# A change to a kernel

A Trainium2 kernel in raw Bass. Each change is traced through the code before it is run; then its result is given, and at the end why.

## The inputs

From the reference program:

~~~python
kernel_name = 'mk_macaron_d1_jaxref_r8_9ac9f4'
~~~

The reference program's inputs, by name, type and shape:

~~~text
L0_attn_hidden_states: float32 [4, 256, 512]
L0_attn_in_proj_w: float32 [18560, 512]
L0_attn_conv_w: float32 [10240, 1, 4]
L0_attn_conv_b: float32 [10240]
L0_attn_dt_bias: float32 [128]
L0_attn_D: float32 [128]
L0_attn_norm_w: float32 [8192]
L0_attn_out_proj_w: float32 [512, 8192]
L0_ffn_base_W: float32 [512, 512]
L0_ffn_router_W: float32 [8, 512]
L0_ffn_lora_A: float32 [8, 512, 16]
L0_ffn_lora_B: float32 [8, 16, 512]
~~~

## The kernel

This version passes the check below. Parts that the changes do not touch are left out, as marked.

~~~python
from contextlib import ExitStack
import concourse.bass as bass
from concourse import mybir
F32 = mybir.dt.float32
F32R = mybir.dt.float32r
ALU = mybir.AluOpType
ACT = mybir.ActivationFunctionType
AX = mybir.AxisListType
P = 128
BATCH, SEQ, HID = 4, 256, 512
TOK = BATCH * SEQ
TT = TOK // P
KT = HID // P
NH, HD = 128, 64
NG = 8
GH = NH // NG
CH = P
TAPS = 4
INTER = NH * HD
XT = INTER // NG // P
WPG = 2 + 2 * XT
HALF = 512
HB = HALF // SEQ
STEPS = 2 * XT
UNITS = 4 + STEPS
OUTS = 16
SUMS = STEPS - 2
QUAD = XT // 2
PAIR = SEQ + CH
NE, RANK = 8, 16
LORA = NE * RANK
# ... lines 32 to 38 stand in the diff
    def sb(name, shape, dt=F32):
        return ctx.enter_context(nc.sbuf_tensor(name, shape, dt))
    m.ident = sb("ident", [P, P])
    m.ones = sb("ones", [P, 1])
    m.res = sb("res", [P, TT, HID])
    m.gacc = sb("gacc", [P, TT, HID])
    m.h_hi = sb("h_hi", [P, KT, TOK], F32R)
    m.h_lo = sb("h_lo", [P, KT, TOK], F32R)
    m.yg_hi = sb("yg_hi", [P, QUAD, 2, HALF], F32R)
    m.yg_lo = sb("yg_lo", [P, QUAD, 2, HALF], F32R)
    m.ncs = sb("ncs", [P, TT, NH])
    m.dtt = sb("dtt", [P, TT, NH])
    m.stat = sb("stat", [P, TT, 6])
    m.mv = sb("mv", [P, TT, 2])
    m.bank = [ctx.enter_context(nc.psum_tensor(f"bank{i}", [P, HALF], F32)) for i in range(8)]
class LayerNorm:
    NAMES = ["stats", "mv", "eps", "sqrt", "rstd", "nmr", "xn", "xt", "hhi", "hlo"]
# ... lines 56 to 62 left out
    def variances(self, dve, i):
# ... lines 64 to 69 left out
        nc.vector.tensor_scalar(self.rstd[:, first:end], m.mv[:, first:end, 1], LN_EPS, None,
                                ALU.add).then_inc(s["eps"], 1)
    def root(self, act, i):
        act.wait_ge(self.s["eps"], i + 1)
        r = self.rstd[:, slice(*self.batches[i])]
        self.nc.scalar.activation(r, r, ACT.Sqrt).then_inc(self.s["sqrt"], 1)
    def scales(self, dve, i):
        nc, s = self.nc, self.s
        at = slice(*self.batches[i])
        dve.wait_ge(s["sqrt"], i + 1)
        nc.vector.reciprocal(self.rstd[:, at], self.rstd[:, at]).then_inc(s["rstd"], 1)
        dve.wait_ge(s["rstd"], i + 1)
        nc.vector.scalar_tensor_tensor(self.nmr[:, at], self.m.mv[:, at, 0], -1.0, self.rstd[:, at],
                                       ALU.mult, ALU.mult).then_inc(s["nmr"], 1)
    def normalise(self, act, t):
        batch = [first <= t < end for first, end in self.batches].index(True)
        act.wait_ge(self.s["nmr"], batch + 1)
        if t >= 4:
            act.wait_ge(self.s["xt"], t - 3)
        self.nc.scalar.activation(self.xn[:, t % 4, :], self.m.res[:, t, :], ACT.Identity,
                                  scale=self.rstd[:, t:t + 1], bias=self.nmr[:, t:t + 1]).then_inc(self.s["xn"], 1)
    def transpose(self, pe, t):
# ... lines 92 to 94 left out
        for k in range(KT):
            last = self.nc.tensor.transpose(self.m.bank[t % 2][:, k * P:(k + 1) * P],
                                            self.xn[:, t % 4, k * P:(k + 1) * P], self.m.ident[:, :])
        last.then_inc(self.s["xt"], 1)
    def round(self, act, t):
        act.wait_ge(self.s["xt"], t + 1)
# ... lines 101 to 109 left out
def three_pass(nc, out, w_hi, w_lo, x_hi, x_lo, first, last):
    nc.tensor.matmul(out, w_hi, x_hi, start=first, stop=False)
    nc.tensor.matmul(out, w_hi, x_lo, start=False, stop=False)
    return nc.tensor.matmul(out, w_lo, x_hi, start=False, stop=last)
def semaphores(nc, ctx, prefix, names):
    return {n: ctx.enter_context(nc.semaphore(f"{prefix}_{n}")) for n in names}
def ffn_phase(nc, m, tag, x_dram, out_dram, base_wt, router_wt, lora_a, lora_b, dt_of=None, ln=None):
    with ExitStack() as ctx:
        def sb(name, shape, dt=F32):
            return ctx.enter_context(nc.sbuf_tensor(f"{tag}_{name}", shape, dt))
        s = semaphores(nc, ctx, tag, [
            "router_in", "a_in", "base_in", "lb_in", "const", "masks", "ra_hi", "ra_lo", "b_hi", "b_lo", "b_lo2",
# ... lines 122 to 147 left out
        MID_BANK, LT_BANK, WT_BANK = m.bank[2], m.bank[3], m.bank[5]
# ... lines 149 to 172 left out
        def _(pool):
            if x_dram is not None:
                nc.gpsimd.memset(m.ident[:, :], 0.0).then_inc(s["const"], 1)
                nc.gpsimd.memset(m.ones[:, :], 1.0).then_inc(s["const"], 1)
                pool.wait_ge(s["const"], 2)
                nc.gpsimd.affine_select(out=m.ident[:, :], in_=m.ident[:, :], compare_op=ALU.not_equal, fill=1.0,
                                        base=0, pattern=[[-1, P]], channel_multiplier=1).then_inc(s["masks"], 1)
            nc.gpsimd.iota(order[:, :, :], pattern=[[0, 4], [-1, NE]], base=NE, channel_multiplier=0,
# ... lines 181 to 197 left out
        def _(act):
# ... lines 199 to 201 left out
            def exponentials(h):
                act.wait_ge(s["lsub"], h + 1)
                nc.scalar.activation(prob[:, h, :, :], prob[:, h, :, :], ACT.Exp).then_inc(s["lexp"], 1)
# ... lines 205 to 239 left out
            if dt_of is not None:
# ... lines 241 to 259 left out
                act.wait_ge(d.ip.s["const"], 1 + 2)
# ... lines 261 to 265 left out
        def _(dve):
# ... lines 267 to 271 left out
            def route(h):
                pr, pk, ke, o1 = (a[:, h, :, :] for a in (prob, pick, key, one1))
                def over(k):
                    return col[:, h, k, :].unsqueeze(2).to_broadcast([P, 4, NE])
                dve.wait_ge(s["ltt"], h + 1)
                both = LT_BANK[:, 0:8 * NE].rearrange("p (t a e) -> p t a e", t=4, a=2)
                then(nc.vector.tensor_copy(pk, both[:, :, 0, :]))
                then(nc.vector.tensor_tensor(logit[:, h, :, :], pk, both[:, :, 1, :], ALU.add))
# ... lines 280 to 282 left out
                then(nc.vector.tensor_reduce(col[:, h, 1, :], pr, AX.X, ALU.add))
                then(nc.vector.reciprocal(col[:, h, 1, :], col[:, h, 1, :]))
                then(nc.vector.tensor_tensor(pr, pr, over(1), ALU.mult))
                then(nc.vector.tensor_reduce(col[:, h, 0, :], pr, AX.X, ALU.max))
                then(nc.vector.tensor_tensor(ke, pr, over(0), ALU.is_equal))
                then(nc.vector.tensor_tensor(ke, ke, order[:, :, :], ALU.mult))
                then(nc.vector.tensor_reduce(col[:, h, 1, :], ke, AX.X, ALU.max))
                then(nc.vector.tensor_tensor(o1, ke, over(1), ALU.is_equal))
                then(nc.vector.scalar_tensor_tensor(pk, o1, -2.0, pr, ALU.mult, ALU.add))
                then(nc.vector.tensor_reduce(col[:, h, 2, :], pk, AX.X, ALU.max))
                then(nc.vector.tensor_tensor(ke, pk, over(2), ALU.is_equal))
                then(nc.vector.tensor_tensor(ke, ke, order[:, :, :], ALU.mult))
                then(nc.vector.tensor_reduce(col[:, h, 3, :], ke, AX.X, ALU.max))
                then(nc.vector.tensor_tensor(pk, ke, over(3), ALU.is_equal))
                then(nc.vector.tensor_tensor(pk, pk, o1, ALU.add))
                then(nc.vector.tensor_tensor(col[:, h, 0, :], col[:, h, 0, :], col[:, h, 2, :], ALU.add))
                then(nc.vector.reciprocal(col[:, h, 0, :], col[:, h, 0, :]))
                then(nc.vector.tensor_tensor(pk, pk, pr, ALU.mult))
                then(nc.vector.scalar_tensor_tensor(pk, pk, 2.0, over(0), ALU.mult, ALU.mult))
                nc.vector.tensor_copy(wide[:, h, :, :].rearrange("p t (e r) -> p t e r", e=NE),
                                      pk.unsqueeze(3).to_broadcast([P, 4, NE, RANK])).then_inc(s["wide"], 1)
            def weigh_mid(h):
# ... lines 305 to 307 left out
                nc.vector.tensor_tensor(mw[:, h, :], mw[:, h, :], WT_BANK[:, :], ALU.mult).then_inc(s["midw"], 1)
# ... lines 309 to 311 left out
            def finish(t):
                dve.wait_ge(s["out"], t + 1)
                nc.vector.scalar_tensor_tensor(m.res[:, t, :], OUT_BANK[t][:, :], 0.5, m.res[:, t, :],
                                               ALU.mult, ALU.add).then_inc(s["res"], 1)
# ... lines 316 to 391 left out
            if dt_of is not None:
# ... lines 393 to 401 left out
                start_at_one(dve, [d.ip.s["const"], d.ip.s["tap"], d.ip.s["evac"]])
# ... lines 403 to 409 left out
        def _(pe):
            def logits(h):
# ... lines 412 to 415 left out
                at = slice(h * HALF, (h + 1) * HALF)
                for k in range(KT):
                    nc.tensor.matmul(LT_BANK[0:2 * NE, :], r_both[:, k, :], m.h_hi[:, k, at], start=k == 0, stop=False)
                for k in range(KT):
                    last = nc.tensor.matmul(LT_BANK[0:NE, :], r_both[:, k, 0:NE], m.h_lo[:, k, at],
                                            start=False, stop=k == KT - 1)
                last.then_inc(s["lt"], 1)
            def lora_a_products(h):
# ... lines 424 to 426 left out
                at = slice(h * HALF, (h + 1) * HALF)
                for k in range(KT):
                    last = three_pass(nc, MID_BANK[:, :], a_hi[:, k, :], a_lo[:, k, :],
                                      m.h_hi[:, k, at], m.h_lo[:, k, at], k == 0, k == KT - 1)
                last.then_inc(s["mid"], 1)
            def transpose_logits(h):
                pe.wait_ge(s["lt_sb"], h + 1)
                for t in range(4):
                    last = nc.tensor.transpose(LT_BANK[:, t * 2 * NE:(t + 1) * 2 * NE], lt[:, h, t * P:(t + 1) * P],
                                               m.ident[0:2 * NE, 0:2 * NE])
                last.then_inc(s["ltt"], 1)
            def transpose_weights(h):
# ... lines 439 to 441 left out
                for t in range(4):
                    last = nc.tensor.transpose(WT_BANK[:, t * P:(t + 1) * P], wide[:, h, t, :], m.ident[:, :])
                last.then_inc(s["wt"], 1)
            def base(t):
# ... lines 446 to 454 left out
                at = slice(t * P, (t + 1) * P)
                for k in range(KT):
                    three_pass(nc, OUT_BANK[t][:, :], m.h_hi[:, k, at], m.h_lo[:, k, at],
                               base_hi[:, k, :], base_lo[:, k, :], k == 0, False)
            def lora_b_products(t):
                h, at = t // 4, slice(t % 4 * P, (t % 4 + 1) * P)
                pe.wait_ge(s["b_lo"], 3)
                pe.wait_ge(s["mw_lo"], h + 1)
                three_pass(nc, OUT_BANK[t][:, :], mw_hi[:, h, at], mw_lo[:, h, at],
# ... lines 464 to 480 left out
            for t in range(3):
                base(t)
            transpose_weights(0)
            base(3)
# ... lines 485 to 490 left out
            base(4)
            base(5)
            transpose_weights(1)
            base(6)
            for t in range(4, 7):
                lora_b_products(t)
            base(7)
# ... lines 498 to 501 left out
            if dt_of is not None:
# ... lines 503 to 506 left out
                start_at_one(pe, [d.ip.s["proj"]])
# ... lines 508 to 512 left out
class DtPart:
    def __init__(self, nc, ctx, m, tag, xn, w_dt, dt_bias, ncs_dram, ip):
        def sb(name, shape, dt=F32):
            return ctx.enter_context(nc.sbuf_tensor(f"dt_{name}", shape, dt))
# ... lines 517 to 525 left out
        self.ones = sb("ones", [P, CH])
# ... lines 527 to 540 left out
    def gpsimd(self, pool):
        nc, s = self.nc, self.s
        nc.gpsimd.iota(self.rank[:, :], pattern=[[0, 1]], base=1, channel_multiplier=1,
# ... lines 544 to 548 left out
        start_at_one(pool, [self.ip.s["wlo"]])
# ... lines 550 to 557 left out
    def project(self, pe, h):
# ... lines 559 to 561 left out
        at = slice(h * HALF, (h + 1) * HALF)
        for k in range(KT):
            last = three_pass(nc, m.bank[3 - h][:, :], self.w_hi[:, k, :], self.w_lo[:, k, :],
                              m.h_hi[:, k, at], m.h_lo[:, k, at], k == 0, k == KT - 1)
        last.then_inc(s["dt"], 1)
    def exp_on_act(self, act, h):
# ... lines 568 to 576 left out
        nc.scalar.activation(self.e[:, h, :], self.a[:, h, :], ACT.Exp, scale=-1.0).then_inc(s["e"], 1)
# ... lines 578 to 580 left out
    def log1p_rest_on_dve(self, dve, h):
# ... lines 582 to 584 left out
        nc.vector.tensor_scalar(u, e, 1.0, None, ALU.add).then_inc(s["one"], 1)
# ... lines 586 to 589 left out
    def sums_on_dve(self, dve, h):
# ... lines 591 to 594 left out
        nc.vector.tensor_tensor(dt, ln1p, rest, ALU.add).then_inc(s["soft"], 1)
# ... lines 596 to 599 left out
        for t in range(4):
            at = slice(t * CH, (t + 1) * CH)
            nc.vector.tensor_tensor_scan(u[:, at], self.ones[:, :], dt[:, at], 0.0,
                                           ALU.mult, ALU.add).then_inc(s["clip"], 1)
        dve.wait_ge(s["clip"], 5 * h + 5)
        for t in range(4):
            at = slice(t * CH, (t + 1) * CH)
            if t % 2 == 0:
                nc.vector.tensor_scalar(ncs[:, at], u[:, at], u[:, (t + 1) * CH - 1:(t + 1) * CH], self.rank[:, 0:1],
                                        ALU.subtract, ALU.mult).then_inc(s["cs"], 1)
            else:
                nc.vector.tensor_scalar(ncs[:, at], u[:, at], self.rank[:, 0:1], None, ALU.mult).then_inc(s["cs"], 1)
    def transpose_rows(self, pe, h):
        nc, m, s = self.nc, self.m, self.s
        pe.wait_ge(s["cs"], 4 * h + 4)
        for src, bank in ((self.ncs, 4), (self.dt, 6)):
            for t in range(4):
                last = nc.tensor.transpose(m.bank[bank + h][:, t * NH:(t + 1) * NH],
                                           src[:, h, t * P:(t + 1) * P], m.ident[:, :])
            last.then_inc(s["tr"], 1)
# ... lines 620 to 631 left out
    st = u - 4
    return 2 + 2 * (st // 2), st % 2, 2 + st // 2
def w_freed(eng, s, g, w):
# ... lines 635 to 637 left out
    if p == -3:
        eng.wait_ge(s["gate"], 1 + STEPS * g - 2)
    elif p == -2:
        eng.wait_ge(s["proj"], 1 + UNITS * g)
    elif p == -1:
        eng.wait_ge(s["gate"], 1 + STEPS * g)
    elif p < 2:
        eng.wait_ge(s["proj"], 1 + UNITS * g + p + 3)
    elif p % 2 == 0:
        eng.wait_ge(s["proj"], 1 + UNITS * g + 4 + p)
    else:
        eng.wait_ge(s["gate"], 1 + STEPS * g + p - 1)
def start_at_one(eng, sems):
    for sem in sems:
        eng.sem_inc(sem, 1)
class InProj:
    def __init__(self, nc, ctx, m, w_in, conv_w, conv_b, d_skip):
        def sb(name, shape, dt=F32):
            return ctx.enter_context(nc.sbuf_tensor(f"mx_{name}", shape, dt))
        self.nc, self.m, self.w_in, self.conv_w, self.conv_b, self.d_skip = nc, m, w_in, conv_w, conv_b, d_skip
        self.s = semaphores(nc, ctx, "mx", [
# ... lines 659 to 665 stand in the diff
        self.w_lo = sb("w_lo", [P, 3, KT, P], F32R)
        self.cw_raw = sb("cw_raw", [P, 2 + XT, TAPS])
        self.cb_raw = sb("cb_raw", [P, 2 + XT])
        self.d_raw = sb("d_raw", [P, XT])
        self.cw = sb("cw", [P, 2 + XT, TAPS])
        self.cb = sb("cb", [P, 2 + XT])
        self.acc = sb("acc", [P, 4, HB, SEQ])
    def load_w(self, sp, g, w):
        if not (first(g) and w < 3):
            sp.wait_ge(self.s["wlo"], 1 + WPG * g + w - 2)
        sp.dma_start(self.w_raw[:, w % 3, :, :], self.w_in[g, w, :, :, :]).then_inc(self.raw_in[w % 3], 16)
    def load_constants(self, sp, g):
        s = self.s
        if not first(g):
            sp.wait_ge(s["const"], 1 + 5 * g)
        sp.dma_start(self.cw_raw[:, :, :], self.conv_w[g, :, :, :]).then_inc(s["const_in"], 16)
        sp.dma_start(self.cb_raw[:, :], self.conv_b[g, :, :]).then_inc(s["const_in"], 16)
        for hd in range(2):
            sp.dma_start(self.d_raw[hd * HD:(hd + 1) * HD, :],
                         self.d_skip[g, hd, :].partition_broadcast(HD)).then_inc(s["const_in"], 16)
# ... lines 686 to 690 left out
    def remainder_w(self, pool, g, w):
        pool.wait_ge(self.s["whi"], 1 + WPG * g + w + 1)
        self.nc.gpsimd.tensor_tensor(self.w_lo[:, w % 3, :, :], self.w_raw[:, w % 3, :, :],
                                     self.w_hi[:, w % 3, :, :].bitcast(F32), ALU.subtract).then_inc(self.s["wlo"], 1)
    def project(self, pe, g, u):
        nc, m, s = self.nc, self.m, self.s
        w, hf, _ = unit_of(u)
        pe.wait_ge(s["wlo"], 1 + WPG * g + w + 1)
        if not (first(g) and u < 2):
            pe.wait_ge(s["tap"], 1 + (TAPS - 1) * (UNITS * g + u - 1))
        at = slice(hf * HALF, (hf + 1) * HALF)
        for k in range(KT):
            last = three_pass(nc, m.bank[u % 2][:, :], self.w_hi[:, w % 3, k, :], self.w_lo[:, w % 3, k, :],
                              m.h_hi[:, k, at], m.h_lo[:, k, at], k == 0, k == KT - 1)
        last.then_inc(s["proj"], 1)
    def conv_constants(self, dve, g):
        nc, s = self.nc, self.s
        dve.wait_ge(s["const_in"], 64 * g + 64)
        dve.wait_ge(s["evac"], 1 + UNITS * g)
        dve.wait_ge(s["tap"], 1 + (TAPS - 1) * UNITS * g)
        nc.vector.tensor_scalar(self.cw[:, :, :], self.cw_raw[:, :, :], 0.5, None, ALU.mult).then_inc(s["const"], 1)
        nc.vector.tensor_scalar(self.cb[:, :], self.cb_raw[:, :], 0.5, None, ALU.mult).then_inc(s["const"], 1)
        dve.wait_ge(s["const"], 1 + 5 * g + 2)
    def evacuate(self, act, g, u):
        s = self.s
        _, _, c = unit_of(u)
        act.wait_ge(s["proj"], 1 + UNITS * g + u + 1)
# ... lines 718 to 720 left out
        elif u < 8:
            act.wait_ge(s["cb"], 1 + 2 * g + (u - 4) // 2 + 1)
        else:
            act.wait_ge(s["ysb"], 1 + STEPS * g + u - 7)
        self.nc.scalar.activation(self.acc[:, u % 4, :, :],
                                  self.m.bank[u % 2][:, :].rearrange("p (b t) -> p b t", b=HB),
                                  ACT.Identity, bias=self.cb[:, c:c + 1],
                                  scale=self.cw[:, c, TAPS - 1:TAPS]).then_inc(s["evac"], 1)
    def tap(self, dve, g, u, k):
# ... lines 730 to 735 left out
        src = self.m.bank[u % 2][:, :].rearrange("p (b t) -> p b t", b=HB)
        dst = self.acc[:, u % 4, :, k:SEQ]
        self.nc.vector.scalar_tensor_tensor(dst, src[:, :, 0:SEQ - k], self.cw[:, c, TAPS - 1 - k:TAPS - k], dst,
                                            ALU.mult, ALU.add).then_inc(s["tap"], 1)
    def taps(self, dve, g, u):
        for k in range(1, TAPS):
            self.tap(dve, g, u, k)
def mixer_phase(nc, m, ip, norm_w, w_out, ncs_dram, next_ln):
    with ExitStack() as ctx:
        def sb(name, shape, dt=F32):
            return ctx.enter_context(nc.sbuf_tensor(f"mx_{name}", shape, dt))
        s, acc, d_raw, w_hi, w_lo = ip.s, ip.acc, ip.d_raw, ip.w_hi, ip.w_lo
        wo_in = [ctx.enter_context(nc.semaphore(f"mx_wo_in{i}")) for i in range(2)]
        cs_in = [ctx.enter_context(nc.semaphore(f"mx_cs_in{i}")) for i in range(2)]
        wo_raw = sb("wo_raw", [P, 2, HID])
        wo_hi = sb("wo_hi", [P, QUAD, HID], F32R)
        wo_lo = sb("wo_lo", [P, QUAD, HID], F32R)
        nw = sb("nw", [P, XT])
        dh = sb("dh", [P, XT])
        gdt = sb("gdt", [P, TT, GH])
        gncs = sb("gncs", [P, TT, GH])
# ... lines 757 to 765 stand in the diff
        ssum = sb("ssum", [P, 2, HALF])
        rms = sb("rms", [P, 2, 4])
        B_UNIT, C_UNIT = 0, 1
        next_ln.xn = csb[:, :, :, :].rearrange("p i h n -> p (i h) n")
        G_BANK, T_BANK, Y_BANK, O_BANK = m.bank[2], m.bank[3], m.bank[4:6], m.bank[6:8]
        def step_slot_freed(eng, sem, g, st):
            if not (first(g) and st == 0):
                eng.wait_ge(sem, 1 + STEPS * g + st - 1)
        def loop_groups(eng, group):
            with eng.Fori(0, NG - 1) as g:
                group(g, True)
            group(NG - 1, False)
        block = ctx.enter_context(nc.Block())
        @block.sync
        def _(sp):
            def load_wo(g, j):
                sp.wait_ge(s["wolo"], 1 + XT * g + max(j - 1, 0))
                sp.dma_start(wo_raw[:, j % 2, :], w_out[g, j, :, :]).then_inc(wo_in[j % 2], 16)
            def load_cs(g, st):
                step_slot_freed(sp, s["decay"], g, st)
                src = ncs_dram[g, st // 2, :, st % 2, :].partition_broadcast(P)
                sp.dma_start(csb[:, st % 2, :, :], src).then_inc(cs_in[st % 2], 16)
            def load_norm_w(g):
                sp.wait_ge(s["wolo"], 1 + XT * g)
                sp.dma_start(nw[:, :], norm_w[g, :, :]).then_inc(s["nw_in"], 16)
# ... lines 791 to 798 left out
            def group(g, more):
                for st in range(STEPS):
                    if st + 5 < WPG:
                        ip.load_w(sp, g, st + 5)
                    elif more:
                        ip.load_w(sp, g + 1, st + 5 - WPG)
                    if st + 2 < STEPS:
                        load_cs(g, st + 2)
                    elif more:
                        load_cs(g + 1, st + 2 - STEPS)
                    if st % 2 == 1 and (st + 1) // 2 < XT:
                        load_wo(g, (st + 1) // 2)
                    if st == 10 and more:
                        ip.load_constants(sp, g + 1)
                if more:
                    load_late(g + 1)
# ... lines 815 to 834 stand in the diff
                i = st % 2
                nc.gpsimd.tensor_tensor(y[:, i, :], y[:, i, :], sg[:, i, :], ALU.mult).then_inc(s["yg"], 1)
            def split_y(g, st):
                i = st % 2
                pool.wait_ge(s["yhi"], 1 + STEPS * g + st + 1)
                nc.gpsimd.tensor_tensor(m.yg_lo[:, st // 2 % QUAD, i, :], y[:, i, :],
                                        m.yg_hi[:, st // 2 % QUAD, i, :].bitcast(F32),
                                        ALU.subtract).then_inc(s["ylo"], 1)
            def sum_squares(g, st):
                i = st % 2
                pool.wait_ge(s["sq"], 1 + STEPS * g + st + 1)
# ... lines 846 to 861 stand in the diff
                        ip.remainder_w(pool, g + 1, st + 4 - WPG)
                    if st >= 1:
                        split_y(g, st - 1)
                    if st >= 3:
                        sum_squares(g, st - 1)
                if more:
                    ip.remainder_w(pool, g + 1, 3)
            loop_groups(pool, group)
        @block.scalar
        def _(act):
            start_at_one(act, [s["th"], s["tg"], s["decay"], s["sq"], s["yhi"], s["wohi"],
                               s["gcopy"], s["root"]])
            def split_wo(g, j):
                act.wait_ge(wo_in[j % 2], 16 * (XT // 2 * g + j // 2 + 1))
                if j == 0:
                    act.wait_ge(s["nw_in"], 16 * g + 16)
                act.wait_ge(s["out"], 1 + OUTS * g + (8 if j >= QUAD else 0))
                nc.scalar.activation(wo_hi[:, j % QUAD, :], wo_raw[:, j % 2, :], ACT.Copy,
                                     scale=nw[:, j:j + 1]).then_inc(s["wohi"], 1)
            def evacuate(g, u):
                ip.evacuate(act, g, u)
            def tanh_conv(g, u):
                act.wait_ge(s["tap"], 1 + (TAPS - 1) * (UNITS * g + u + 1))
                act.wait_ge(s["conv"], 1 + UNITS * g + max(u - 1, 0))
                nc.scalar.activation(th[:, u % 2, :], acc[:, u % 4, :, :].rearrange("p b t -> p (b t)"),
# ... lines 887 to 906 stand in the diff
                act.wait_ge(s["gate"], 1 + STEPS * g + st + 1)
                act.wait_ge(s["yg"], 1 + STEPS * g + max(st - 1, 0))
                nc.scalar.activation(sg[:, st % 2, :], G_BANK[:, :], ACT.Tanh, scale=0.5).then_inc(s["tg"], 1)
            def round_y(g, st):
                q, i = st // 8, st % 2
                act.wait_ge(s["yg"], 1 + STEPS * g + st + 1)
                act.wait_ge(s["out"], 1 + OUTS * g + (4 * (i + 1) if q else 0))
                nc.scalar.activation(m.yg_hi[:, st // 2 % QUAD, i, :], y[:, i, :], ACT.Copy).then_inc(s["yhi"], 1)
            def square(g, st):
                i = st % 2
                if st < 2:
                    act.wait_ge(s["ss"], 1 + 2 * g)
                else:
                    act.wait_ge(s["ssum"], 1 + SUMS * g + max(st - 3, 0))
                nc.scalar.activation(ssum[:, i, :] if st < 2 else sq[:, i, :], y[:, i, :],
                                     ACT.Square).then_inc(s["sq"], 1)
            def keep_quad(g, hf, tiles):
                for t in tiles:
                    n = 4 * hf + t
                    act.wait_ge(s["out"], 1 + OUTS * g + n + 1)
                    act.wait_ge(s["outsb"], 1 + 8 * g)
                    nc.scalar.activation(m.gacc[:, n, :], O_BANK[n % 2][:, :], ACT.Copy).then_inc(s["gcopy"], 1)
            def root(g, hf):
                act.wait_ge(s["ms"], 1 + 2 * g + hf + 1)
                nc.scalar.activation(rms[:, hf, :], rms[:, hf, :], ACT.Sqrt).then_inc(s["root"], 1)
            act.wait_ge(s["const"], 1 + 3)
# ... lines 933 to 943 left out
            def group(g, more):
                for st in range(STEPS):
# ... lines 946 to 948 left out
                    if not here and more:
                        act.wait_ge(s["const"], 1 + 5 * (g + 1) + 3)
# ... lines 951 to 954 left out
                    elif more:
# ... lines 956 to 987 left out
                    tanh_conv(g + 1, 2)
                    evacuate(g + 1, 3)
                root(g, 1)
                if not more:
                    next_ln.root(act, 0)
                    for t in range(4):
                        next_ln.normalise(act, t)
                    for t in range(4):
                        next_ln.round(act, t)
                    next_ln.root(act, 1)
                if more:
                    ip.round_w(act, g + 1, 3)
                    tanh_conv(g + 1, 3)
                    evacuate(g + 1, 4)
                    tanh_conv(g + 1, 4)
            loop_groups(act, group)
# ... lines 1004 to 1010 stand in the diff
                dve.wait_ge(s["th"], 1 + UNITS * g + u + 1)
                a = acc[:, u % 4, :, :].rearrange("p b t -> p (b t)")
                nc.vector.scalar_tensor_tensor(a, th[:, u % 2, :], 1.0, a, ALU.add, ALU.mult).then_inc(s["conv"], 1)
            def keep_bc(g, hf):
                dve.wait_ge(s["cb"], 1 + 2 * g + hf + 1)
# ... lines 1016 to 1037 stand in the diff
                dve.wait_ge(s["y"], 1 + STEPS * g + max(st - 1, 0))
                nc.vector.tensor_tensor(
                    xd[:, i, :, :, :], T_BANK[:, :].rearrange("p (t h c) -> p t h c", h=2, c=HD),
                    gdt[:, 4 * hf:4 * hf + 4, 2 * j:2 * j + 2].unsqueeze(3).to_broadcast([P, 4, 2, HD]),
                    ALU.mult).then_inc(s["xd"], 1)
            def skip_y(g, st):
                i, j = st % 2, st // 2
                dve.wait_ge(s["y"], 1 + STEPS * g + st + 1)
                dve.wait_ge(s["sq"], 1 + STEPS * g + max(st - 1, 0))
                dve.wait_ge(s["ylo"], 1 + STEPS * g + max(st - 1, 0))
                x = acc[:, st % 4, :, :].rearrange("p b t -> p (b t)")
                nc.vector.scalar_tensor_tensor(y[:, i, :], x, dh[:, j:j + 1], Y_BANK[i][:, :],
                                               ALU.mult, ALU.add).then_inc(s["ysb"], 1)
            def silu_gate(g, st):
                dve.wait_ge(s["tg"], 1 + STEPS * g + st + 1)
                a = sg[:, st % 2, :]
                nc.vector.scalar_tensor_tensor(a, a, 1.0, G_BANK[:, :], ALU.add, ALU.mult).then_inc(s["sg"], 1)
            def split_wo(g, j):
                dve.wait_ge(s["wohi"], 1 + XT * g + j + 1)
                nc.vector.scalar_tensor_tensor(wo_lo[:, j % QUAD, :], wo_raw[:, j % 2, :], nw[:, j:j + 1],
                                               wo_hi[:, j % QUAD, :].bitcast(F32),
                                               ALU.mult, ALU.subtract).then_inc(s["wolo"], 1)
            def mean_square(g, hf):
                dve.wait_ge(s["ss"], 1 + 2 * g + hf + 1)
                dve.wait_ge(s["outsb"], 1 + 8 * g)
                nc.vector.tensor_scalar(rms[:, hf, :], T_BANK[:, 4 * hf:4 * hf + 4], 1.0 / (XT * P), RMS_EPS,
                                        ALU.mult, ALU.add).then_inc(s["ms"], 1)
            def inverse(g, hf):
                dve.wait_ge(s["root"], 1 + 2 * g + hf + 1)
                nc.vector.reciprocal(rms[:, hf, :], rms[:, hf, :]).then_inc(s["inv"], 1)
                dve.wait_ge(s["inv"], 1 + 2 * g + hf + 1)
            def add_quads(g, n):
                dve.wait_ge(s["gcopy"], 1 + 8 * g + 8)
                dve.wait_ge(s["out"], 1 + OUTS * g + 8 + n + 1)
                nc.vector.tensor_tensor(m.gacc[:, n, :], O_BANK[n % 2][:, :], m.gacc[:, n, :],
                                        ALU.add).then_inc(s["gsum"], 1)
            def add_group(g, n):
                dve.wait_ge(s["gsum"], 1 + 8 * g + n + 1)
                nc.vector.scalar_tensor_tensor(m.res[:, n, :], m.gacc[:, n, :], rms[:, n // 4, n % 4:n % 4 + 1],
                                               m.res[:, n, :], ALU.mult, ALU.add).then_inc(s["outsb"], 1)
            def decay_constants(g):
                dve.wait_ge(s["decay"], 1 + STEPS * g)
                nc.vector.tensor_copy(gncs[:, :, :], m.ncs[:, :, bass.ds(g * GH, GH)]).then_inc(s["const"], 1)
            def head_constants(g):
                dve.wait_ge(s["xd"], 1 + STEPS * g)
                dve.wait_ge(s["ysb"], 1 + STEPS * g)
                nc.vector.tensor_scalar(dh[:, :], d_raw[:, :], 0.5, None, ALU.mult).then_inc(s["const"], 1)
                nc.vector.tensor_scalar(gdt[:, :, :], m.dtt[:, :, bass.ds(g * GH, GH)], 0.5, None,
                                        ALU.mult).then_inc(s["const"], 1)
                dve.wait_ge(s["const"], 1 + 5 * g + 5)
            decay_constants(0)
# ... lines 1089 to 1101 stand in the diff
                for st in range(STEPS):
                    if st >= 1:
                        skip_y(g, st - 1)
                    silu_conv(g, st + 4)
                    if st == 1:
                        keep_bc(g, 1)
                    make_mix(g, st)
                    scale_x(g, st)
                    here = st + 1 < STEPS
# ... lines 1111 to 1120 stand in the diff
                        split_wo(g, st // 2 - 1)
                    elif st == 7:
                        split_wo(g, 3)
                    elif st in (11, 13, 15):
                        split_wo(g, (st - 3) // 2)
                    if here or more:
                        ip.tap(dve, gn, un, 3)
                    silu_gate(g, st)
                    if st == STEPS - 2 and more:
                        ip.conv_constants(dve, g + 1)
                        decay_constants(g + 1)
                split_wo(g, 7)
                skip_y(g, STEPS - 1)
                if more:
                    silu_conv(g + 1, 0)
                    head_constants(g + 1)
                mean_square(g, 0)
# ... lines 1138 to 1155 left out
                if not more:
                    for n in range(4):
                        dve.wait_ge(s["outsb"], 1 + 8 * g + n + 1)
# ... lines 1159 to 1171 left out
                if not more:
                    for n in (4, 5):
                        dve.wait_ge(s["outsb"], 1 + 8 * g + n + 1)
# ... lines 1175 to 1180 left out
                if not more:
                    dve.wait_ge(s["outsb"], 1 + 8 * g + 7)
# ... lines 1183 to 1188 left out
            loop_groups(dve, group)
        @block.tensor
        def _(pe):
            start_at_one(pe, [s["gate"], s["xt"], s["y"], s["cb"], s["out"], s["ss"]])
            def b_dot_c(g, hf):
                pe.wait_ge(s["conv"], 1 + UNITS * g + 2 * hf + 2)
                if hf == 0:
                    pe.wait_ge(s["ysb"], 1 + STEPS * g)
                else:
                    pe.wait_ge(s["outsb"], 1 + 8 * g)
                banks = Y_BANK if hf == 0 else O_BANK
                for b in range(HB):
                    bb, cc = acc[:, 2 * hf + B_UNIT, b, :], acc[:, 2 * hf + C_UNIT, b, :]
                    nc.tensor.matmul(banks[b][:, 0:SEQ], bb[:, 0:CH], cc, start=True, stop=True)
                    last = nc.tensor.matmul(banks[b][:, SEQ:PAIR], bb[:, CH:SEQ], cc[:, CH:SEQ],
                                            start=True, stop=True)
                last.then_inc(s["cb"], 1)
            def transpose_x(g, st):
                pe.wait_ge(s["conv"], 1 + UNITS * g + st + 5)
                if st == 0:
                    pe.wait_ge(s["ms"], 1 + 2 * g)
                pe.wait_ge(s["xd"], 1 + STEPS * g + st)
                for t in range(2 * HB):
                    last = nc.tensor.transpose(T_BANK[:, t * P:(t + 1) * P],
                                               acc[:, st % 4, t // 2, t % 2 * CH:(t % 2 + 1) * CH], m.ident[:, :])
                last.then_inc(s["xt"], 1)
            def project_gate(g, st):
                w, hf = 3 + 2 * (st // 2), st % 2
                pe.wait_ge(s["wlo"], 1 + WPG * g + w + 1)
                pe.wait_ge(s["sg"], 1 + STEPS * g + st)
                at = slice(hf * HALF, (hf + 1) * HALF)
                for k in range(KT):
                    last = three_pass(nc, G_BANK[:, :], w_hi[:, w % 3, k, :], w_lo[:, w % 3, k, :],
                                      m.h_hi[:, k, at], m.h_lo[:, k, at], k == 0, k == KT - 1)
                last.then_inc(s["gate"], 1)
            def mix_tokens(g, st):
                i = st % 2
                pe.wait_ge(s["xd"], 1 + STEPS * g + st + 1)
                pe.wait_ge(s["mix"], 1 + STEPS * g + st + 1)
                if st == 0:
                    pe.wait_ge(s["cbt"], 1 + 2 * g + 1)
                else:
                    pe.wait_ge(s["ysb"], 1 + STEPS * g + st - 1)
                for b in range(HB):
                    c0 = b * SEQ
# ... lines 1234 to 1244 stand in the diff
                pe.wait_ge(s["wolo"], 1 + XT * g + QUAD * (q + 1))
                for t in tiles:
                    n = 8 * q + 4 * hf + t
                    if n < 2:
                        pe.wait_ge(s["cbt"], 1 + 2 * g + 2)
                    elif n < 10:
                        pe.wait_ge(s["gcopy"], 1 + 8 * g + n - 1)
                    else:
                        pe.wait_ge(s["gsum"], 1 + 8 * g + n - 9)
                    for r in range(QUAD):
                        at = slice(t * P, (t + 1) * P)
                        last = three_pass(nc, O_BANK[n % 2][:, :], m.yg_hi[:, r, hf, at], m.yg_lo[:, r, hf, at],
                                          wo_hi[:, r, :], wo_lo[:, r, :], r == 0, r == QUAD - 1)
                    last.then_inc(s["out"], 1)
            def sum_over_channels(g, hf):
                pe.wait_ge(s["ssum"], 1 + SUMS * g + SUMS - 1 + hf)
                pe.wait_ge(s["xd"], 1 + STEPS * g + STEPS)
                for t in range(4):
                    last = nc.tensor.matmul(T_BANK[:, 4 * hf + t:4 * hf + t + 1], ssum[:, hf, t * P:(t + 1) * P],
                                            m.ones[:, :], start=True, stop=True)
                last.then_inc(s["ss"], 1)
# ... lines 1266 to 1268 left out
            def group(g, more):
                for st in range(STEPS):
                    if st + 1 < STEPS:
                        ip.project(pe, g, st + 5)
                    elif more:
                        ip.project(pe, g + 1, 0)
                    transpose_x(g, st)
                    if st == 0:
                        b_dot_c(g, 1)
                    project_gate(g, st)
                    mix_tokens(g, st)
                    if st in (7, 8):
                        project_out(g, 0, st - 7)
                if more:
                    ip.project(pe, g + 1, 1)
                sum_over_channels(g, 0)
                project_out(g, 1, 0)
                if more:
                    ip.project(pe, g + 1, 2)
                    b_dot_c(g + 1, 0)
                    ip.project(pe, g + 1, 3)
                sum_over_channels(g, 1)
                project_out(g, 1, 1, range(2))
                if more:
                    ip.project(pe, g + 1, 4)
                    project_out(g, 1, 1, range(2, 4))
                else:
                    for t in (0, 1):
                        next_ln.transpose(pe, t)
                    project_out(g, 1, 1, range(2, 3))
                    for t in (2, 3):
                        next_ln.transpose(pe, t)
                    project_out(g, 1, 1, range(3, 4))
            loop_groups(pe, group)
# ... lines 1303 to 1313 left out
def kernel(**inputs):
# ... lines 1315 to 1320 left out
    order = [[2 * nt + g, 2 * nt + NG + g]
             + [t for j in range(XT) for t in (nt + g * XT + j, g * XT + j)] for g in range(NG)]
    conv_order = [[nt + g, nt + NG + g] + [g * XT + j for j in range(XT)] for g in range(NG)]
    conv_w = a["attn_conv_w"].reshape(-1, P, TAPS)[np.array(conv_order)]
    conv_b = a["attn_conv_b"].reshape(-1, P)[np.array(conv_order)]
    arrays = {
        "x": a["attn_hidden_states"].reshape(TOK, HID),
        "w_in": tiles[np.array(order)],
        "w_dt": tiles[2 * nt + 2 * NG],
# ... lines 1330 to 1332 left out
        "d_skip": a["attn_D"].reshape(NG, XT, 2).transpose(0, 2, 1),
        "norm_w": a["attn_norm_w"].reshape(NG, XT, P).transpose(0, 2, 1),
        "w_out": a["attn_out_proj_w"].T.reshape(NG, XT, P, HID),
# ... lines 1336 to 1344 left out
    ncs_dram = nc.dram_tensor("cs_rows", (NG, XT, 2, 2, HALF), F32, kind="Internal").ap()
# ... lines 1346 to 1348 left out
    return r.results[0]["out"].reshape(BATCH, SEQ, HID)
~~~

## The check

Each version is built for the chip and then run in the instruction-level simulator with its race detector on. The run must end, and the outputs must be finite and agree with the reference within bounds. A version can fail by a data race, a semaphore race, a deadlock, NaN or inf, wrong values, a read of memory that it has not written, or a refusal by the build. The simulator fills memory that was never written with NaN and refuses most reads of bytes that still belong to an earlier tile. The race detector takes semaphore waits and drains, with what follows from them, as order. Queue order serves between TensorE's matmuls and transposes, except in the row-tile case below; on another engine it does not order a compute instruction's write after an earlier compute instruction's read, whatever the distance. It also counts as data races, when nothing orders them, two engines on one PSUM bank and 32-partition quadrant, reads included; two matmuls from different row tiles of one tiling mode into one bank and quadrant; and two Pool instructions in which different Q7 cores both read or both write the same 16 partitions, the cores being counted from each operand's start partition. A wait on an engine's compute instruction covers its earlier compute instructions. Most reads of SBUF or PSUM bytes last written under another tensor's name are refused, padding included.

## Change 1, to the kernel above

~~~diff
--- before.py
+++ after.py
@@ -32,7 +32,6 @@
 LN_EPS = 1e-5
 RMS_EPS = 1e-5
 DT_MIN, DT_MAX = 0.001, 100.0
-MASKED = 1e30
 class Chip:
     pass
 def place_constants(nc, ctx, m):
@@ -659,7 +658,7 @@
             "mask", "const_in", "nw_in", "const", "proj", "gate", "xt", "y", "cb", "out", "ss",
             "evac", "th", "tg", "decay", "sq", "yhi", "whi", "wohi", "gcopy", "root",
             "tap", "conv", "mix", "xd", "sg", "ysb", "cbt", "gsum", "outsb", "ms", "inv", "wolo",
-            "yg", "ylo", "ssum", "wlo", "masked0", "masked1"])
+            "yg", "ylo", "ssum", "wlo"])
         self.raw_in = [ctx.enter_context(nc.semaphore(f"mx_raw_in{i}")) for i in range(3)]
         self.w_raw = sb("w_raw", [P, 3, KT, P])
         self.w_hi = sb("w_hi", [P, 3, KT, P], F32R)
@@ -757,9 +756,9 @@
         csb = sb("csb", [P, 2, 2, HALF])
         th = sb("th", [P, 2, HALF])
         xd = sb("xd", [P, 2, HB * 2, 2, HD])
-        mix = sb("mix", [P, 2, HB, 2, PAIR])
+        mix = sb("mix", [P, 2, 2, HB, PAIR])
         cbt = sb("cbt", [P, 2, HB, PAIR])
-        mask = sb("mask", [P, CH])
+        causal = sb("causal", [P, PAIR])
         sg = sb("sg", [P, 2, HALF])
         y = sb("y", [P, 2, HALF])
         sq = sb("sq", [P, 2, HALF])
@@ -815,20 +814,12 @@
             loop_groups(sp, group)
         @block.gpsimd
         def _(pool):
-            start_at_one(pool, [s["yg"], s["ylo"], s["ssum"], s["masked1"]])
-            nc.gpsimd.memset(mask[:, :], 0.0).then_inc(s["mask"], 1)
+            start_at_one(pool, [s["yg"], s["ylo"], s["ssum"]])
+            nc.gpsimd.memset(causal[:, :], 1.0).then_inc(s["mask"], 1)
             pool.wait_ge(s["mask"], 1)
-            nc.gpsimd.affine_select(out=mask[:, :], in_=mask[:, :], compare_op=ALU.is_ge, fill=MASKED, base=0,
-                                    pattern=[[1, CH]], channel_multiplier=-1).then_inc(s["mask"], 1)
-            pool.wait_ge(s["mask"], 2)
-            def mask_second(g, st):
-                i = st % 2
-                pool.wait_ge(cs_in[i], 16 * (STEPS // 2 * g + st // 2 + 1))
-                step_slot_freed(pool, s["y"], g, st)
-                rows = csb[:, i, :, :].rearrange("p h (b l) -> p b h l", b=HB)[:, :, :, CH:SEQ]
-                nc.gpsimd.tensor_tensor(mix[:, i, :, :, SEQ:PAIR], rows,
-                                        mask[:, :].unsqueeze(1).unsqueeze(1).to_broadcast([P, HB, 2, CH]),
-                                        ALU.add).then_inc(s["masked1"], 1)
+            for at in (slice(0, CH), slice(SEQ, PAIR)):
+                nc.gpsimd.affine_select(out=causal[:, at], in_=causal[:, at], compare_op=ALU.is_ge, fill=0.0, base=0,
+                                        pattern=[[1, CH]], channel_multiplier=-1).then_inc(s["mask"], 1)
             def gate_y(g, st):
                 pool.wait_ge(s["ysb"], 1 + STEPS * g + st + 1)
                 pool.wait_ge(s["sg"], 1 + STEPS * g + st + 1)
@@ -846,16 +837,11 @@
                 if st >= 4:
                     pool.wait_ge(s["ssum"], 1 + SUMS * g + st - 3)
                 nc.gpsimd.tensor_tensor(ssum[:, i, :], ssum[:, i, :], sq[:, i, :], ALU.add).then_inc(s["ssum"], 1)
-            mask_second(0, 0)
             ip.remainder_w(pool, 0, 3)
             def group(g, more):
                 for st in range(STEPS + 1):
                     if st >= 1:
                         gate_y(g, st - 1)
-                    if st + 1 < STEPS:
-                        mask_second(g, st + 1)
-                    elif st + 1 == STEPS and more:
-                        mask_second(g + 1, 0)
                     if st + 4 < WPG:
                         ip.remainder_w(pool, g, st + 4)
                     elif more:
@@ -887,20 +873,20 @@
                                      ACT.Tanh).then_inc(s["th"], 1)
             def decay_from_first(g, st):
                 i, j, hf = st % 2, st // 2, st % 2
-                act.wait_ge(s["masked0"], 1 + STEPS * g + st + 1)
+                act.wait_ge(cs_in[i], 16 * (STEPS // 2 * g + st // 2 + 1))
                 step_slot_freed(act, s["y"], g, st)
                 for b in range(HB):
                     for hd in range(2):
                         tile, head = 2 * (HB * hf + b), 2 * j + hd
-                        nc.scalar.activation(mix[:, i, b, hd, 0:SEQ], csb[:, i, hd, b * SEQ:(b + 1) * SEQ], ACT.Exp,
+                        nc.scalar.activation(mix[:, i, hd, b, 0:SEQ], csb[:, i, hd, b * SEQ:(b + 1) * SEQ], ACT.Exp,
                                              bias=gncs[:, tile, head:head + 1], scale=-1.0)
             def decay_from_second(g, st):
                 i, j, hf = st % 2, st // 2, st % 2
-                act.wait_ge(s["masked1"], 1 + STEPS * g + st + 1)
                 for b in range(HB):
                     for hd in range(2):
                         tile, head = 2 * (HB * hf + b) + 1, 2 * j + hd
-                        last = nc.scalar.activation(mix[:, i, b, hd, SEQ:PAIR], mix[:, i, b, hd, SEQ:PAIR], ACT.Exp,
+                        last = nc.scalar.activation(mix[:, i, hd, b, SEQ:PAIR],
+                                                    csb[:, i, hd, b * SEQ + CH:(b + 1) * SEQ], ACT.Exp,
                                                     bias=gncs[:, tile, head:head + 1], scale=-1.0)
                 last.then_inc(s["decay"], 1)
             def tanh_gate(g, st):
@@ -1004,7 +990,7 @@
         @block.vector
         def _(dve):
             start_at_one(dve, [s["conv"], s["mix"], s["xd"], s["sg"], s["ysb"], s["cbt"], s["gsum"],
-                               s["outsb"], s["ms"], s["inv"], s["wolo"], s["masked0"]])
+                               s["outsb"], s["ms"], s["inv"], s["wolo"]])
             def taps(g, u):
                 ip.taps(dve, g, u)
             def silu_conv(g, u):
@@ -1016,22 +1002,16 @@
                 dve.wait_ge(s["mix"], 1 + STEPS * g)
                 banks = Y_BANK if hf == 0 else O_BANK
                 for b in range(HB):
-                    last = nc.vector.tensor_copy(cbt[:, hf, b, :], banks[b][:, 0:PAIR])
+                    last = nc.vector.tensor_tensor(cbt[:, hf, b, :], banks[b][:, 0:PAIR], causal[:, :], ALU.mult)
                 last.then_inc(s["cbt"], 1)
             def make_mix(g, st):
                 i, hf = st % 2, st % 2
                 dve.wait_ge(s["decay"], 1 + STEPS * g + st + 1)
                 if st < 2:
                     dve.wait_ge(s["cbt"], 1 + 2 * g + st + 1)
-                a = mix[:, i, :, :, :]
-                nc.vector.tensor_tensor(a, a, cbt[:, hf, :, :].unsqueeze(2).to_broadcast([P, HB, 2, PAIR]),
-                                        ALU.mult).then_inc(s["mix"], 1)
-            def mask_first(g, st):
-                i = st % 2
-                dve.wait_ge(cs_in[i], 16 * (STEPS // 2 * g + st // 2 + 1))
-                rows = csb[:, i, :, :].rearrange("p h (b l) -> p (h b) l", b=HB)[:, :, 0:CH]
-                nc.vector.tensor_tensor(rows, rows, mask[:, :].unsqueeze(1).to_broadcast([P, 2 * HB, CH]),
-                                        ALU.add).then_inc(s["masked0"], 1)
+                a = mix[:, i, :, :, :].rearrange("p h b l -> p h (b l)")
+                both = cbt[:, hf, :, :].rearrange("p b l -> p (b l)").unsqueeze(1).to_broadcast([P, 2, HB * PAIR])
+                nc.vector.scalar_tensor_tensor(a, a, 1.0, both, ALU.min, ALU.mult).then_inc(s["mix"], 1)
             def scale_x(g, st):
                 i, j, hf = st % 2, st // 2, st % 2
                 dve.wait_ge(s["xt"], 1 + STEPS * g + st + 1)
@@ -1089,13 +1069,11 @@
             head_constants(0)
             silu_conv(0, 0)
             silu_conv(0, 1)
-            dve.wait_ge(s["mask"], 2)
-            mask_first(0, 0)
             taps(0, 2)
             taps(0, 3)
             silu_conv(0, 2)
-            mask_first(0, 1)
             silu_conv(0, 3)
+            dve.wait_ge(s["mask"], 3)
             keep_bc(0, 0)
             taps(0, 4)
             def group(g, more):
@@ -1111,10 +1089,6 @@
                     gn, un = (g, st + 5) if here else (g + 1, 0)
                     if here or more:
                         ip.tap(dve, gn, un, 1)
-                    if st + 2 < STEPS:
-                        mask_first(g, st + 2)
-                    elif more:
-                        mask_first(g + 1, st + 2 - STEPS)
                     if here or more:
                         ip.tap(dve, gn, un, 2)
                     if st in (2, 4, 6):
@@ -1234,11 +1208,11 @@
                     for hd in range(2):
                         rows = slice(hd * HD, (hd + 1) * HD)
                         nc.tensor.matmul(Y_BANK[i][rows, c0:c0 + SEQ], xd[:, i, 2 * b, hd, :],
-                                         mix[:, i, b, hd, 0:SEQ], start=True, stop=False)
+                                         mix[:, i, hd, b, 0:SEQ], start=True, stop=False)
                     for hd in range(2):
                         rows = slice(hd * HD, (hd + 1) * HD)
                         last = nc.tensor.matmul(Y_BANK[i][rows, c0 + CH:c0 + SEQ], xd[:, i, 2 * b + 1, hd, :],
-                                                mix[:, i, b, hd, SEQ:PAIR], start=False, stop=True)
+                                                mix[:, i, hd, b, SEQ:PAIR], start=False, stop=True)
                 last.then_inc(s["y"], 1)
             def project_out(g, q, hf, tiles=range(4)):
                 pe.wait_ge(s["ylo"], 1 + STEPS * g + 8 * q + 7 + hf)
~~~

### Trace

1. The hunks, in the diff's order.
 - `MASKED` is deleted.
 - Semaphores `masked0` and `masked1` are deleted.
 - `mix` changes from [P,2,HB,2,PAIR] to [P,2,2,HB,PAIR], so the head now comes before the batch. `mask` [P,CH] becomes `causal` [P,PAIR].
 - Pool fills `causal` with one memset and two selects on `mask`; `mask_second` and its calls are deleted.
 - ACT waits on `cs_in` in `decay_from_first`. `decay_from_second` reads `csb` instead of `mix` and has no wait of its own.
 - DVE's `keep_bc` multiplies by `causal`. `make_mix` becomes min-then-multiply. `mask_first` and its calls are deleted. A wait for `mask` 3 is added.
 - PE indexes `mix` as `[:, i, hd, b, ...]`.

2. Sizes and shapes. PAIR is 256+128=384 and `mix` keeps 2·2·2·384 elements. `causal` adds 256 fp32, 1 KiB per partition, and the total cannot be formed from the printed lines. In `make_mix`, `a` is [P,2,768]. `both` merges [P,2,384] to [P,768] and broadcasts to [P,2,768]. The shapes agree, and the argument order is that of the other `scalar_tensor_tensor` calls: (a min 1.0) mult both.

3. Are all `mix` bytes written before DVE reads them? For each hd and b, ACT writes 0:256 in `decay_from_first` and 256:384 in `decay_from_second`. The last activation increments `decay`, and `make_mix` waits for `1 + STEPS * g + st + 1`. PE reads the same index order. The layout is consistent at writer, modifier and reader.

4. Construction of `causal`. The memset raises `mask` to 1 and Pool waits for 1, so the selects' read-after-write is closed. The selects touch 0:128 and 256:384; they are disjoint and both start at partition 0, so each Q7 core stays on its own partitions. They raise `mask` to 3, and DVE's `wait_ge(s["mask"], 3)` needs all three increments; no proper subset reaches 3. The wait stands before `keep_bc(0, 0)`, and later `keep_bc` calls follow it on DVE. Pool does this before any cross-engine wait, so no cycle forms here.

5. Is the mask the right triangle? The select keeps where column minus partition is at least 0 and fills 0.0 elsewhere. Partition is source token s, column is destination l. Columns 0:128 are chunk one against itself, 128:256 are later destinations and stay 1, and 256:384 are chunk two against itself. This matches the two matmuls in `b_dot_c`.

6. `keep_bc` operands: PSUM input, SBUF input, SBUF output. The Trainium skill's PSUM page allows VectorE one tensor input from PSUM, and here there is exactly one. Its rewrite of `cbt` still waits for `mix` at `1 + STEPS * g`, covering all readers in the previous group.

7. Can an unmasked exponent spoil the values? The argument is gncs[s] − csb[l]. For allowed l ≥ s the scaled sums do not decrease, so the result is at most 1 up to rounding, and min 1 leaves it in place. For l < s the argument can be large and positive: rank reaches 128 and sums run over up to 128 tokens, so Exp may give +inf. The next instruction takes min(inf, 1) = 1 and then multiplies by a `cbt` that is 0 there, giving 0. The order min-then-mult matters: inf·0 is never formed. PE sees only finite numbers. The check names outputs as finite, while an infinity does stand in `mix` between ACT and DVE; that remains the one uncertainty.

8. ACT's read of `csb`. Group 0, st=0: the wait is 16·1 on `cs_in[0]`. At g=3, st=7 it is 16·(24+3+1)=448 on `cs_in[1]`. At the end, g=7, st=15, it is 16·64=1024. Each slot receives 8 loads per group, so these counts match. The next load of a slot, `load_cs(g, st + 2)`, waits for `decay` at `1 + STEPS * g + st + 1`, after both decay functions of st. Therefore one DMA at a time is in flight per semaphore, and the write into `csb` is ordered after every ACT read. No DVE or Pool access to `csb` remains in the printed lines.

9. Does `decay_from_second` lose ordering with its wait on `masked1`? That wait carried `cs_in` and `y`. `decay_from_first` of the same step takes both on the same engine: `cs_in` and `step_slot_freed(act, s["y"], g, st)`. At st=2, g=0, `y` ≥ 2 means PE finished step 0, the last reader of slot 0, and PE had waited on `mix` from DVE. At g=1, st=0, `y` ≥ 16 means step 14 of group 0 is done. The calling order in ACT's group loop is left out; `decay` is raised only by the second function, which already had to cover the first.

10. What else did the removed waits carry? From `masked0`, ACT learned DVE's progress through `scale_x` of st−2. Now `y` of st−2 implies `mix` and `xd` of st−2, so that knowledge returns. ACT's other writes have their own waits: `th` on `conv`, `sg` on `yg`, `sq` on `ssum`; its reads of `gncs` wait on `const`. Pool's `gate_y`, `split_y`, `sum_squares` and `remainder_w` each name their producers. DVE's `mask_first` guarded only `csb`.

11. The alias `next_ln.xn` over `csb`. ACT later writes `xn` over bytes it read in the decays, and queue order on ACT would not order write after read. `normalise` waits for `nmr`, which DVE issues after `make_mix(7, 15)` waited for the final `decay`. That chain closes the reuse.

12. Weighing. The riskiest new access is ACT reading `csb` directly in `decay_from_second`. It is closed by `act.wait_ge(cs_in[i], ...)` in `decay_from_first` and by `load_cs` waiting on `decay`. The possible infinity is clamped before it meets a zero. No printed line yields a race, a stall or a wrong number, so the forecast is a pass, with the transient infinity the main reservation.

Verdict before the run: it passes the check (chance of passing: 80 in 100).

### Result

The version produced NaN or inf.

~~~text
NonfiniteError: dt.float32@mx_csb_set:[[2048, 128], [1, 256]]_acted has 2020 nonfinite elements, 6.16455078125%
~~~

## Trying a fix

Step 7 left this open. The 256-wide `csb` read is `decay_from_first`'s Exp, and 2020 of its 128·256 results are nonfinite, before `make_mix` can take its minimum. `decay_from_second` has the same slip. The exponent must be clamped before Exp.

~~~diff
--- before.py
+++ after.py
@@ -659,5 +659,5 @@
             "evac", "th", "tg", "decay", "sq", "yhi", "whi", "wohi", "gcopy", "root",
             "tap", "conv", "mix", "xd", "sg", "ysb", "cbt", "gsum", "outsb", "ms", "inv", "wolo",
-            "yg", "ylo", "ssum", "wlo"])
+            "yg", "ylo", "ssum", "wlo", "clamp"])
         self.raw_in = [ctx.enter_context(nc.semaphore(f"mx_raw_in{i}")) for i in range(3)]
         self.w_raw = sb("w_raw", [P, 3, KT, P])
@@ -857,5 +857,5 @@
         def _(act):
             start_at_one(act, [s["th"], s["tg"], s["decay"], s["sq"], s["yhi"], s["wohi"],
-                               s["gcopy"], s["root"]])
+                               s["gcopy"], s["root"], s["clamp"]])
             def split_wo(g, j):
                 act.wait_ge(wo_in[j % 2], 16 * (XT // 2 * g + j // 2 + 1))
@@ -879,6 +879,6 @@
                     for hd in range(2):
                         tile, head = 2 * (HB * hf + b), 2 * j + hd
-                        nc.scalar.activation(mix[:, i, hd, b, 0:SEQ], csb[:, i, hd, b * SEQ:(b + 1) * SEQ], ACT.Exp,
-                                             bias=gncs[:, tile, head:head + 1], scale=-1.0)
+                        nc.scalar.activation(mix[:, i, hd, b, 0:SEQ], csb[:, i, hd, b * SEQ:(b + 1) * SEQ], ACT.Relu,
+                                             bias=gncs[:, tile, head:head + 1], scale=1.0)
             def decay_from_second(g, st):
                 i, j, hf = st % 2, st // 2, st % 2
@@ -887,7 +887,10 @@
                         tile, head = 2 * (HB * hf + b) + 1, 2 * j + hd
                         last = nc.scalar.activation(mix[:, i, hd, b, SEQ:PAIR],
-                                                    csb[:, i, hd, b * SEQ + CH:(b + 1) * SEQ], ACT.Exp,
-                                                    bias=gncs[:, tile, head:head + 1], scale=-1.0)
-                last.then_inc(s["decay"], 1)
+                                                    csb[:, i, hd, b * SEQ + CH:(b + 1) * SEQ], ACT.Relu,
+                                                    bias=gncs[:, tile, head:head + 1], scale=1.0)
+                last.then_inc(s["clamp"], 1)
+                act.wait_ge(s["clamp"], 1 + STEPS * g + st + 1)
+                a = mix[:, i, :, :, :].rearrange("p h b l -> p (h b l)")
+                nc.scalar.activation(a, a, ACT.Exp, scale=-1.0).then_inc(s["decay"], 1)
             def tanh_gate(g, st):
                 act.wait_ge(s["gate"], 1 + STEPS * g + st + 1)
@@ -1058,5 +1061,6 @@
             def decay_constants(g):
                 dve.wait_ge(s["decay"], 1 + STEPS * g)
-                nc.vector.tensor_copy(gncs[:, :, :], m.ncs[:, :, bass.ds(g * GH, GH)]).then_inc(s["const"], 1)
+                nc.vector.tensor_scalar(gncs[:, :, :], m.ncs[:, :, bass.ds(g * GH, GH)], -1.0, None,
+                                        ALU.mult).then_inc(s["const"], 1)
             def head_constants(g):
                 dve.wait_ge(s["xd"], 1 + STEPS * g)
~~~

With `gncs` negated, Relu gives max(`csb` − ncs, 0), so Exp with scale −1 stays within 0 to 1 up to rounding, and allowed pairs keep their values. The wait on `clamp` orders Exp after all eight Relus; it gains one count per step, from one, as `decay` does. `decay` still covers the reads of `csb` and `gncs`. The risks are a use of `gncs` in a left-out line and a second fault that the first hid. Chance of passing: 86 in 100.

The patched version passed the check.

The run bears out the clamp before Exp: no Exp result is nonfinite and the outputs agree. It tested the hunks only together, and not on a chip. The patch cures the fault and keeps `causal`; `mask_first` and `mask_second` stay deleted. It gives up a direct Exp from `csb`: ACT runs eight Relus, a wait on `clamp` and one Exp per step. `ALU.min` in `make_mix` is left with only rounding to catch.

## Why change 1 failed

The deciding rule is the check's: it lists "NaN or inf" apart from "wrong values", and the message shows that an activation's own result is tested. Before the change, `mask_first` and `mask_second` added `MASKED` = 1e30 to the entries with l < s before Exp, so their exp was about 0. The chip likely takes no harm from the failing version: whether Exp gives inf or a huge finite value, the minimum with 1.0 is 1, and `cbt` is 0 there through `causal`.

The trace in hindsight. Step 7 found the fault and kept it only as a reservation, because it read the check as "outputs as finite". The check lists "NaN or inf" among the failures without limiting it to outputs. The printed code made the overflow more than a remote chance: `rank` is built with `base=1` and `channel_multiplier=1`, so it reaches 128 and multiplies running sums over 128 tokens. Step 12 then named another access as the riskiest and forecast a pass, although the Exp lines in print yield the inf that the check refuses.

Step 11's claim that `nmr` follows `make_mix(7, 15)` rests on a `scales` call that is not printed. A printed chain does it: `root(g, 1)` on ACT precedes `normalise` and waits for `ms`, which DVE's `mean_square` raises after the last `make_mix`. In the patched version ACT's own wait on `clamp` also orders the reads of `csb`, since they are now the Relus. The counts in steps 8 and 9 (448, 1024, `y` ≥ 16) hold.

To carry over. When a mask moves from before an exponential to after it, check whether the unmasked argument can pass fp32's overflow point: a later min-and-zero may save the value, but a check on intermediate results rejects the inf at the activation itself.
